# Placement of the unit-table comparison scratch inside the shared `tmp` buffer of the sparse expert dispatch

A Trainium2 kernel in raw Bass, reviewed for correctness before it was run.

## The reference

~~~python
import numpy as np
import jax
import jax.numpy as jnp
def _softmax(x, axis=-1):
    return jax.nn.softmax(x, axis=axis)
def _gelu(x):
    return jax.nn.gelu(x, approximate=True)
def _silu(x):
    return jax.nn.silu(x)
def _sigmoid(x):
    return jax.nn.sigmoid(x)
def _layernorm(x, axis=-1, eps=1e-05):
    m = jnp.mean(x, axis=axis, keepdims=True)
    v = jnp.var(x, axis=axis, keepdims=True)
    return (x - m) / jnp.sqrt(v + eps)
def _scatter_add(tgt, idx, src, axis=0):
    return tgt.at[idx].add(src)
def _segment_sum(src, seg, n):
    return jax.ops.segment_sum(src, seg, n)
kernel_name = 'mk_adaln_ffn_d2_seqx_r4_18578f'
def setup_inputs(seed: int=0):
    np.random.seed(seed)
    _w = jnp.asarray
    def _rec_inputs():
        import jax
        import jax.numpy as jnp
        _rk = jax.random.key(seed)
        x = -0.000125 + 0.9999 * jax.random.normal(jax.random.fold_in(_rk, 1), (64, 64, 256), jnp.float32)
        _lenS = 64 - jax.random.randint(jax.random.fold_in(_rk, 7), (64,), 0, max(1, 64 // 4) + 1, jnp.int32)
        _lenS2 = 64 - jax.random.randint(jax.random.fold_in(_rk, 8), (64,), 0, max(1, 64 // 4) + 1, jnp.int32)
        cond_1024 = -0.00493535 + 1.00056 * jax.random.normal(jax.random.fold_in(_rk, 11), (64, 256), jnp.float32)
        return (x, cond_1024)
    x, cond_1024 = _rec_inputs()
    def _L0_cond_setup():
        import jax, jax.numpy as jnp
        import numpy as np
        import math
        N, T, D, H = (64, 128, 256, 256)
        key = jax.random.key(seed)
        k1, k2, k3, k4 = jax.random.split(key, 4)
        x = jax.random.normal(k1, (N, T, D), dtype=jnp.float32)
        h0 = jax.random.normal(k2, (N, H), dtype=jnp.float32)
        Wx = jax.random.normal(k3, (D, 4 * H), dtype=jnp.float32) / math.sqrt(D)
        Wh = jax.random.normal(k4, (H, 4 * H), dtype=jnp.float32) / math.sqrt(H)
        b = jnp.zeros((4 * H,), dtype=jnp.float32)
        return {'x': x, 'h0': h0, 'Wx': Wx, 'Wh': Wh, 'b': b}
    _L0_cond_all = _L0_cond_setup()
    _L0_cond_in = {k: v for k, v in _L0_cond_all.items() if k in ('Wx', 'Wh', 'b')}
    del _L0_cond_all
    def _L0_ffn_setup():
        import jax, jax.numpy as jnp
        import numpy as np
        BLOCK = 32
        W_BITS = 4
        ACT_BITS = 16
        def act_qdq(x):
            qmax = 2.0 ** (ACT_BITS - 1) - 1.0
            scale = jnp.maximum(jnp.max(jnp.abs(x)) / qmax, 1e-12)
            return jnp.clip(jnp.round(x / scale), -qmax - 1.0, qmax) * scale
        def fixed_qdq_u16(x):
            scale = 1.0 / 65536.0
            return jnp.clip(jnp.round(x / scale), 0.0, 65535.0) * scale
        def lpbq_dequant(w):
            O, I = w.shape
            qmax = 2.0 ** (W_BITS - 1) - 1.0
            wb = w.reshape(O, I // BLOCK, BLOCK)
            s = jnp.maximum(jnp.max(jnp.abs(wb), axis=-1, keepdims=True) / qmax, 1e-12)
            wq = jnp.clip(jnp.round(wb / s), -qmax - 1.0, qmax) * s
            return wq.reshape(O, I)
        key = jax.random.key(seed)
        k1, k2, k3, k4 = jax.random.split(key, 4)
        B, S, H, I = (2, 1024, 256, 768)
        x = jax.random.normal(k1, (B, S, H), jnp.float32)
        w_gate = jax.random.normal(k2, (I, H), jnp.float32) * 0.02
        w_up = jax.random.normal(k3, (I, H), jnp.float32) * 0.02
        w_down = jax.random.normal(k4, (H, I), jnp.float32) * 0.02
        return {'x': x, 'w_gate': w_gate, 'w_up': w_up, 'w_down': w_down}
    _L0_ffn_all = _L0_ffn_setup()
    _L0_ffn_in = {k: v for k, v in _L0_ffn_all.items() if k in ('w_gate', 'w_up', 'w_down')}
    del _L0_ffn_all
    def _L1_cond_setup():
        import jax, jax.numpy as jnp
        import numpy as np
        import math
        N, T, D, H = (64, 128, 256, 256)
        key = jax.random.key(seed)
        k1, k2, k3, k4 = jax.random.split(key, 4)
        x = jax.random.normal(k1, (N, T, D), dtype=jnp.float32)
        h0 = jax.random.normal(k2, (N, H), dtype=jnp.float32)
        Wx = jax.random.normal(k3, (D, H), dtype=jnp.float32) / math.sqrt(D)
        Wh = jax.random.normal(k4, (H, H), dtype=jnp.float32) / math.sqrt(H)
        b = jnp.zeros((H,), dtype=jnp.float32)
        return {'x': x, 'h0': h0, 'Wx': Wx, 'Wh': Wh, 'b': b}
    _L1_cond_all = _L1_cond_setup()
    _L1_cond_in = {k: v for k, v in _L1_cond_all.items() if k in ('Wx', 'Wh', 'b')}
    del _L1_cond_all
    def _L1_ffn_setup():
        import jax, jax.numpy as jnp
        import numpy as np
        D = 256
        H = 512
        E = 8
        TOP_K = 2
        N_SHARED = 1
        B, S = (2, 256)
        key = jax.random.key(seed)
        ks = jax.random.split(key, 12)
        sc = 0.02
        return {'hidden': jax.random.normal(ks[0], (B, S, D), jnp.float32), 'router_w': jax.random.normal(ks[1], (D, E), jnp.float32) * sc, 'router_b': jnp.zeros((E,), jnp.float32), 'sw1': jax.random.normal(ks[2], (D, H), jnp.float32) * sc, 'sb1': jnp.zeros((H,), jnp.float32), 'sw2': jax.random.normal(ks[3], (H, D), jnp.float32) * sc, 'sb2': jnp.zeros((D,), jnp.float32), 'rw1': jax.random.normal(ks[4], (E, D, H), jnp.float32) * sc, 'rb1': jnp.zeros((E, H), jnp.float32), 'rw2': jax.random.normal(ks[5], (E, H, D), jnp.float32) * sc, 'rb2': jnp.zeros((E, D), jnp.float32)}
    _L1_ffn_all = _L1_ffn_setup()
    _L1_ffn_in = {k: v for k, v in _L1_ffn_all.items() if k in ('router_w', 'router_b', 'sw1', 'sb1', 'sw2', 'sb2', 'rw1', 'rb1', 'rw2', 'rb2')}
    del _L1_ffn_all
    return {'x': x, 'cond_1024': cond_1024, 'L0_cond_Wx': _L0_cond_in['Wx'], 'L0_cond_Wh': _L0_cond_in['Wh'], 'L0_cond_b': _L0_cond_in['b'], 'L0_ffn_w_gate': _L0_ffn_in['w_gate'], 'L0_ffn_w_up': _L0_ffn_in['w_up'], 'L0_ffn_w_down': _L0_ffn_in['w_down'], 'L1_cond_Wx': _L1_cond_in['Wx'], 'L1_cond_Wh': _L1_cond_in['Wh'], 'L1_cond_b': _L1_cond_in['b'], 'L1_ffn_router_w': _L1_ffn_in['router_w'], 'L1_ffn_router_b': _L1_ffn_in['router_b'], 'L1_ffn_sw1': _L1_ffn_in['sw1'], 'L1_ffn_sb1': _L1_ffn_in['sb1'], 'L1_ffn_sw2': _L1_ffn_in['sw2'], 'L1_ffn_sb2': _L1_ffn_in['sb2'], 'L1_ffn_rw1': _L1_ffn_in['rw1'], 'L1_ffn_rb1': _L1_ffn_in['rb1'], 'L1_ffn_rw2': _L1_ffn_in['rw2'], 'L1_ffn_rb2': _L1_ffn_in['rb2']}
def reference(x, cond_1024, L0_cond_Wx, L0_cond_Wh, L0_cond_b, L0_ffn_w_gate, L0_ffn_w_up, L0_ffn_w_down, L1_cond_Wx, L1_cond_Wh, L1_cond_b, L1_ffn_router_w, L1_ffn_router_b, L1_ffn_sw1, L1_ffn_sb1, L1_ffn_sw2, L1_ffn_sb2, L1_ffn_rw1, L1_ffn_rb1, L1_ffn_rw2, L1_ffn_rb2):
    import jax
    import jax.numpy as jnp
    def _L0_cond_ref(x, h0, Wx, Wh, b):
        import jax, jax.numpy as jnp
        import numpy as np
        import math
        N, T, D, H = (64, 128, 256, 256)
        Hdim = h0.shape[1]
        xW = jnp.einsum('ntd,dg->ntg', x, Wx) + b
        def step(carry, xw_t):
            prev_h, prev_c = carry
            a = xw_t + prev_h @ Wh
            i = jax.nn.sigmoid(a[:, :Hdim])
            f = jax.nn.sigmoid(a[:, Hdim:2 * Hdim])
            o = jax.nn.sigmoid(a[:, 2 * Hdim:3 * Hdim])
            g = jnp.tanh(a[:, 3 * Hdim:])
            next_c = f * prev_c + i * g
            next_h = o * jnp.tanh(next_c)
            return ((next_h, next_c), next_h)
        c0 = jnp.zeros_like(h0)
        _, hs = jax.lax.scan(step, (h0, c0), jnp.swapaxes(xW, 0, 1))
        return jnp.swapaxes(hs, 0, 1)
    def _L0_ffn_ref(x, w_gate, w_up, w_down):
        import jax, jax.numpy as jnp
        import numpy as np
        BLOCK = 32
        W_BITS = 4
        ACT_BITS = 16
        def act_qdq(x):
            qmax = 2.0 ** (ACT_BITS - 1) - 1.0
            scale = jnp.maximum(jnp.max(jnp.abs(x)) / qmax, 1e-12)
            return jnp.clip(jnp.round(x / scale), -qmax - 1.0, qmax) * scale
        def fixed_qdq_u16(x):
            scale = 1.0 / 65536.0
            return jnp.clip(jnp.round(x / scale), 0.0, 65535.0) * scale
        def lpbq_dequant(w):
            O, I = w.shape
            qmax = 2.0 ** (W_BITS - 1) - 1.0
            wb = w.reshape(O, I // BLOCK, BLOCK)
            s = jnp.maximum(jnp.max(jnp.abs(wb), axis=-1, keepdims=True) / qmax, 1e-12)
            wq = jnp.clip(jnp.round(wb / s), -qmax - 1.0, qmax) * s
            return wq.reshape(O, I)
        x = act_qdq(x)
        up = act_qdq(x @ lpbq_dequant(w_up).T)
        gate = act_qdq(x @ lpbq_dequant(w_gate).T)
        sig = fixed_qdq_u16(jax.nn.sigmoid(gate))
        gate = act_qdq(gate * sig)
        o = act_qdq(gate * up)
        return o @ lpbq_dequant(w_down).T
    def _L1_cond_ref(x, h0, Wx, Wh, b):
        import jax, jax.numpy as jnp
        import numpy as np
        import math
        N, T, D, H = (64, 128, 256, 256)
        xW = jnp.einsum('ntd,dh->nth', x, Wx) + b
        def step(prev_h, xw_t):
            next_h = jnp.tanh(prev_h @ Wh + xw_t)
            return (next_h, next_h)
        _, hs = jax.lax.scan(step, h0, jnp.swapaxes(xW, 0, 1))
        return jnp.swapaxes(hs, 0, 1)
    def _L1_ffn_ref(hidden, router_w, router_b, sw1, sb1, sw2, sb2, rw1, rb1, rw2, rb2):
        import jax, jax.numpy as jnp
        import numpy as np
        D = 256
        H = 512
        E = 8
        TOP_K = 2
        N_SHARED = 1
        B, S = (2, 256)
        b, s, d = hidden.shape
        T = b * s
        flat = hidden.reshape(T, d)
        router_logits = flat @ router_w + router_b
        router_probs = jax.nn.softmax(router_logits, axis=-1)
        topk_probs, topk_idx = jax.lax.top_k(router_probs, TOP_K)
        weights = jnp.zeros_like(router_probs).at[jnp.arange(T)[:, None], topk_idx].add(topk_probs)
        sh = jax.nn.gelu(flat @ sw1 + sb1, approximate=False)
        shared_out = (sh @ sw2 + sb2) / N_SHARED
        h1 = jax.nn.gelu(jnp.einsum('td,edh->teh', flat, rw1) + rb1[None], approximate=False)
        expert_out = jnp.einsum('teh,ehd->ted', h1, rw2) + rb2[None]
        mixed = jnp.einsum('ted,te->td', expert_out, weights)
        return (shared_out + mixed).reshape(b, s, d)
    x = x + _L0_ffn_ref(_L0_cond_ref(x, cond_1024, L0_cond_Wx, L0_cond_Wh, L0_cond_b), L0_ffn_w_gate, L0_ffn_w_up, L0_ffn_w_down)
    x = x + _L1_ffn_ref(_L1_cond_ref(x, cond_1024, L1_cond_Wx, L1_cond_Wh, L1_cond_b), L1_ffn_router_w, L1_ffn_router_b, L1_ffn_sw1, L1_ffn_sb1, L1_ffn_sw2, L1_ffn_sb2, L1_ffn_rw1, L1_ffn_rb1, L1_ffn_rw2, L1_ffn_rb2)
    return x
_drawn_inputs = setup_inputs
def setup_inputs(seed=0):
    import zlib
    import numpy as np
    out = dict(_drawn_inputs(seed))
    spreads = {'L0_cond_b': (0.0, 0.8),
     'L1_cond_b': (0.0, 0.766),
     'L1_ffn_router_b': (0.0, 0.47),
     'L1_ffn_sb1': (0.0, 0.985),
     'L1_ffn_sb2': (0.0, 0.1),
     'L1_ffn_rb1': (0.0, 0.8),
     'L1_ffn_rb2': (0.0, 0.351)}
    factors = {'cond_1024': 7.628,
     'L0_cond_Wx': 8.0,
     'L0_cond_Wh': 8.0,
     'L0_ffn_w_gate': 8.0,
     'L0_ffn_w_up': 8.0,
     'L0_ffn_w_down': 8.0,
     'L1_ffn_rw1': 4.786,
     'L1_ffn_rw2': 4.313}
    for name, (base, spread) in spreads.items():
        noise = np.random.default_rng([zlib.crc32(name.encode()), seed]).standard_normal(out[name].shape)
        drawn = base * np.exp(spread * noise) if base else spread * noise
        out[name] = jnp.asarray(drawn.astype(out[name].dtype))
    for name, factor in factors.items():
        out[name] = (out[name] * factor).astype(out[name].dtype)
    return out
~~~

## The kernel before

This version failed with a data race:

~~~text
RaceCondition: Single-core race (core 0)
WRITE(tmp) without proper synchronization with prior op READ(tmp) which is PE instruction #10586, but this WRITE is only synchronized with PE instructions through #10573.
Prior Instruction I-5096 :  PE Matmult wait:S[w9t_done]>=9 out=[dt.float32@ps_set+2048:[[4096, 128], [1, 256]]] in=[dt.float16@b2_x_set:[[256, 27], [1, 256]], dt.float16@tmp_set+6144:[[8192, 27], [1, 128]]] start_tensor_calc=False stop_tensor_calc=True tile_size=(32, 128) tile_position=(0, 0) 
Current Instruction I-11063 : DVE TensorTensor wait:S[table]>=10 out=[dt.float32@tmp_set+3072:[[4096, 128], [1, 320]]] in=[dt.float32@shape_consts_set+42:[[82, 128], [1, 40], [0, 8]], dt.float32@wt_l_set+552:[[2304, 128], [0, 40], [1, 8]]] op=AluOpType.is_ge  update:S[table]++1
~~~

Parts that the change does not touch are left out, as marked.

~~~python
from contextlib import ExitStack
import concourse.bass as bass
from concourse import mybir
ALU = mybir.AluOpType
ACT = mybir.ActivationFunctionType
AX = mybir.AxisListType
F32 = mybir.dt.float32
F16 = mybir.dt.float16
I16 = mybir.dt.int16
U16 = mybir.dt.uint16
I32 = mybir.dt.int32
U32 = mybir.dt.uint32
ds = bass.ds
P = 128
N = 64
T = 64
D = 256
KD = D // P
SC = KD * N
TILES = T // 2
GATES = 4 * D
I0 = 768
IT = I0 // P
H1 = 512
HT = H1 // P
E = 8
SLOTS = E + 1
SUPERS = 8
SUPER_T = T // SUPERS
GROUP = 3
CH = 4
PAIRS = TILES // 2
NEXT = ((0, 1), (2, 3), (4,), (5,))
BLOCK = 1024
BLOCKS = CH * IT
WBLK = 32
PIECES = 3 * I0 // P
QMAX = 32767.0
TINY = 1e-12
WS = 256.0
BIAS_SLOTS0 = GATES // P
BIAS_SLOTS1 = D // P
GATE_ORDER = [0, 1, 2, 3, 6, 7, 4, 5]
EARLY_FILLS = 2
REGION = T * N
TOP_K = 2
HALVES = 2
UROWS = HALVES * P
UNITS = T * N * TOP_K // UROWS + E
DUMMY = E
ROW = 2 * D + 2 * 2 * SLOTS
W_AT = D
DST_AT = D + SLOTS
RING = 4
NOWHERE = 1.0e6
K_DST, K_LANE, K_BASE, K_UNIT = 0, TILES, TILES + HALVES, TILES + HALVES + E
K_COLS = K_UNIT + UNITS
def mixed_layers(nc, a, rows_dram, pairs_dram, out):
    with ExitStack() as ctx:
        def sb(name, shape, dt):
            return ctx.enter_context(nc.sbuf_tensor(name, shape, dt))
        def sem(name):
            return ctx.enter_context(nc.semaphore(name))
        ps = ctx.enter_context(nc.psum_tensor("ps", [P, 8, 512], F32))
        big = sb("big", [P, BLOCKS * BLOCK], F32)
        big16 = big[:, :].bitcast(F16)
        xn = sb("xn", [P, TILES, D], F32)
        xh = sb("xh", [P, T * SC], F16)
        xl = sb("xl", [P, T * SC], F16)
        xh_v = xh[:, :].rearrange("p (k t n) -> p k t n", k=KD, n=N)
        xl_v = xl[:, :].rearrange("p (k t n) -> p k t n", k=KD, n=N)
        wt_h = sb("wt_h", [P, PIECES, D], F16)
        wt_l = sb("wt_l", [P, PIECES, D], F16)
        rx_h = sb("rx_h", [P, KD * D], F16)
        rx_l = sb("rx_l", [P, KD * D], F16)
        rh_h = sb("rh_h", [P, KD * D], F16)
        rh_l = sb("rh_l", [P, KD * D], F16)
        tmp = sb("tmp", [P, 4096], F32)
        ident = sb("ident", [P, P], F32)
        ones_row = sb("ones_row", [1, P], F32)
        cstate = sb("cstate", [P, 2 * SC], F32)
        r0 = sb("r0", [P, 2, SC], F16)
        sel1 = sb("sel1", [2 * BIAS_SLOTS1, SC], F16)
        braw1 = sb("braw1", [2 * BIAS_SLOTS1, P], F32)
        bhi1 = sb("bhi1", [2 * BIAS_SLOTS1, P], F16)
        brow1 = sb("brow1", [2 * BIAS_SLOTS1, P], F16)
        nlow0 = sb("nlow0", [2 * BIAS_SLOTS0, 1], F32)
        nlow1 = sb("nlow1", [2 * BIAS_SLOTS1, 1], F32)
        nlow2 = sb("nlow2", [3 * SLOTS, 1], F32)
        wr_raw = sb("wr_raw", [P, KD * E], F32)
        wr_h = sb("wr_h", [P, KD * E], F16)
        wr_l = sb("wr_l", [P, KD * E], F16)
        rb_all = sb("rb_all", [P, E], F32)
        b1_n = sb("b1_n", [SLOTS * HT, P], F32)
        b1_t = sb("b1_t", [P, SLOTS * HT], F32)
        b2_raw = sb("b2_raw", [3 * SLOTS, D], F32)
        b2_x = sb("b2_x", [3 * SLOTS, D], F16)
        maxes = sb("maxes", [P, 4, 64], F32)
        colmax = sb("colmax", [P, 8], F32)
        top = sb("top", [1, 8], F32)
        sc = sb("sc", [P, 24], F32)
        blk_s = sb("blk_s", [P, 3, 16], F32)
        mrow = sb("mrow", [P, 16], F32)
        before = sb("before", [P, E, E], F32)
        consts = sb("shape_consts", [P, K_COLS], F32)
        ident16 = sb("ident16", [P, P], F16)
        tri16 = sb("tri16", [P, P], F16)
        ones16 = sb("ones16", [P, P], F16)
        chosen = sb("chosen", [P, 4, E], F16)
        carry = sb("carry", [P, 2, E], F32)
        row_j = sb("row_j", [P, 4, TOP_K], U32)
        w9 = sb("w9", [P, 4, SLOTS], F32)
        w9x = sb("w9x", [P, 4, 3 * SLOTS], F16)
        cond_n = tmp[0:N, 0:D]
        sel0 = tmp[0:2 * BIAS_SLOTS0, 256:512].bitcast(F16)
        braw0 = tmp[0:2 * BIAS_SLOTS0, 512:640]
        bhi0 = tmp[0:2 * BIAS_SLOTS0, 640:704].bitcast(F16)
        brow0 = tmp[0:2 * BIAS_SLOTS0, 704:768].bitcast(F16)
        w9t = tmp[0:3 * SLOTS, 3072:3328].bitcast(F16)
        cmp_a = tmp[:, 3584:3840].rearrange("p (t e j) -> p t e j", e=E, j=E)
        cmp_b = tmp[:, 3840:4096].rearrange("p (t e j) -> p t e j", e=E, j=E)
        hr = cstate[:, SC:2 * SC]
        b2_hi = cstate[0:3 * SLOTS, 0:D // 2].bitcast(F16)
        def part(start, cols):
            return big[:, start:start + cols]
        wx_h = part(0, 1024).bitcast(F16)
        wx_l = part(1024, 1024).bitcast(F16)
        wh_h = part(2048, 1024).bitcast(F16)
        wh_l = part(3072, 1024).bitcast(F16)
        wn = part(4096, PIECES * D).rearrange("p (q c) -> p q c", c=D)
        wx_raw = part(8704, 2048)
        wh_raw = part(10752, 2048)
        rx_raw = part(12800, 512)
        rh_raw = part(13312, 512)
        gc = part(13824, 4 * SC)
        og = part(14336, SC)
        cell = gc[:, 3 * SC:4 * SC]
        igfc = cstate[:, :]
        tc = part(14592, SC)
        hb = part(14720, 2 * SC).bitcast(F16).rearrange("p (s h c) -> p s h c", s=2, h=2)
        xt = part(14976, 512).bitcast(F16).rearrange("p (s h c) -> p s h c", s=2, h=2)
        wd = part(15488, 512)
        w16 = part(16000, 256).bitcast(I16)
        hs = part(16384, T * SC)
        tmp_i = tmp[:, :].bitcast(I16)
        tmp_u = tmp[:, :].bitcast(U16)
        qb = [tmp_i[:, i * BLOCK:(i + 1) * BLOCK] for i in range(2)]
        sq = [tmp_u[:, (2 + i) * BLOCK:(3 + i) * BLOCK] for i in range(2)]
        x2h = [tmp[:, 2048 + 512 * i:2304 + 512 * i].bitcast(F16) for i in range(4)]
        x2l = [tmp[:, 2304 + 512 * i:2560 + 512 * i].bitcast(F16) for i in range(4)]
        xs = tmp[:, 1024:2048].rearrange("p (c d) -> p c d", c=4)
        stage = tmp[:, 0:2048].rearrange("p (m c) -> p m c", m=2)
        hf = [tmp[:, 2048 + 512 * i:2560 + 512 * i] for i in range(2)]
        EXP = 4096
        H1_AT = SLOTS * EXP
        def h1(part_, ht):
            at = H1_AT + part_ * 2048 + ht * 512
            return big16[:, at:at + 512]
        rows = wt_h[:, :, :].rearrange("p q c -> p (q c)")[:, 0:4 * ROW].rearrange("p (t c) -> p t c", c=ROW)
        empty = wt_l[:, :, :].rearrange("p q c -> p (q c)")[:, 0:ROW]
        rows32 = wt_h[:, :, :].rearrange("p q c -> p (q c)")[:, 0:4 * ROW].bitcast(F32).rearrange(
            "p (t c) -> p t c", c=ROW // 2)
        empty32 = empty.bitcast(F32)
        spare = wt_l[:, :, :].rearrange("p q c -> p (q c)").bitcast(F32)[:, 512:]
        count = spare[:, 0:6 * E].rearrange("p (i e) -> p i e", e=E)
        place = spare[:, 48:48 + 4 * E].rearrange("p (t e) -> p t e", e=E)
        place_j = spare[:, 80:80 + 4 * TOP_K * E].rearrange("p (t j e) -> p t j e", j=TOP_K, e=E)
        tiles_i = spare[:, 144:144 + E].bitcast(I32)
        fill_i = spare[:, 152:152 + HALVES * E].bitcast(U32)
        dst_i = spare[:, 176:176 + HALVES * RING].bitcast(U32)
        unit_f = spare[:, 192:192 + 2 * UNITS].rearrange("p (i u) -> p i u", i=2)
        lg, zz, ee, rank = (spare[:, at:at + 4 * E].rearrange("p (t e) -> p t e", e=E) for at in range(384, 512, 4 * E))
        unit_i = spare[:, 512:512 + 2 * UNITS].bitcast(I32).rearrange("p (i u) -> p i u", i=2)
        xr = [xh[:, u * HALVES * ROW:(u + 1) * HALVES * ROW].rearrange("p (h c) -> p h c", h=HALVES) for u in range(RING)]
        xr32 = [xh[:, u * HALVES * ROW:(u + 1) * HALVES * ROW].bitcast(F32).rearrange("p (h c) -> p h c", h=HALVES)
                for u in range(RING)]
        XT = 2 * KD * UROWS
        xrt = [xl[:, u * XT:(u + 1) * XT] for u in range(2)]
        H = HT * UROWS
        h1r = [xl[:, 2 * XT + 2 * u * H:2 * XT + 2 * (u + 1) * H] for u in range(2)]
        hfr = [tmp[:, 2048 + u * H:2048 + (u + 1) * H] for u in range(2)]
        yr = [tmp[:, u * HALVES * D:(u + 1) * HALVES * D] for u in range(RING)]
        reached = tmp[:, 3072:3072 + UNITS * E].rearrange("p (i e) -> p i e", e=E)
        pairs = big[:, 0:SUPERS * 2048].rearrange("p (s t c) -> p s t c", s=SUPERS, t=4)
        block_v = big[:, :].rearrange("p (b c) -> p b c", c=BLOCK)
        d_x0, d_x1, d_cond, d_wx, d_wh, d_b, d_ffn, d_rnn, d_moe_small, d_out = (
            sem(s) for s in ("d_x0", "d_x1", "d_cond", "d_wx", "d_wh", "d_b", "d_ffn", "d_rnn", "d_moe_small", "d_out"))
        d_stage = [sem("d_stage1"), sem("d_stage2")]
        const_step = sem("const_step")
        cond_t = sem("cond_t")
        prep_v = sem("prep_v")
        h_hi = sem("h_hi")
        h_lo = sem("h_lo")
        w0_hi = sem("w0_hi")
        ifg_done, o_done = sem("ifg_done"), sem("o_done")
        ifg_tanh, o_tanh, c_tanh = sem("ifg_tanh"), sem("o_tanh"), sem("c_tanh")
        igfc_done, c_done, hs_done, hmax_done = (
            sem(s) for s in ("igfc_done", "c_done", "hs_done", "hmax_done"))
        x_staged = sem("x_staged")
        x_tr, xt_hi, xt_lo = sem("x_tr"), sem("xt_hi"), sem("xt_lo")
        wq_step = sem("wq_step")
        w_tr, wt_hi_done, wt_lo_done = sem("w_tr"), sem("wt_hi_done"), sem("wt_lo_done")
        m_col, m_row, m_top, m_all, m_step = (sem(s) for s in ("m_col", "m_row", "m_top", "m_all", "m_step"))
        xq_int, xq_hi, xq_lo = sem("xq_int"), sem("xq_hi"), sem("xq_lo")
        pair_done, pair_free_v, pair_free_a = sem("pair_done"), sem("pair_free_v"), sem("pair_free_a")
        gate_max = sem("gate_max")
        gate_q, gate_t, gate_s, gated, gated_max = (
            sem(s) for s in ("gate_q", "gate_t", "gate_s", "gated", "gated_max"))
        up_q, gated_q, prod, prod_max = sem("up_q"), sem("gated_q"), sem("prod"), sem("prod_max")
        o_int, o_hi, o_lo = sem("o_int"), sem("o_hi"), sem("o_lo")
        down, x2_new, x2_hi, x2_lo, x2_tr, x2_out = (
            sem(s) for s in ("down", "x2_new", "x2_hi", "x2_lo", "x2_tr", "x2_out"))
        e_hi, e_lo = sem("e_hi"), sem("e_lo")
        b1_tr, b1_ready = sem("b1_tr"), sem("b1_ready")
        r_sum, r_tanh, r_hi, r_lo = sem("r_sum"), sem("r_tanh"), sem("r_hi"), sem("r_lo")
        d_const, empty_made, d_rows = sem("d_const"), sem("empty_made"), sem("d_rows")
        d_fill = [sem(f"d_fill{e}") for e in range(E)]
        d_super = [sem(f"d_super{i}") for i in range(SUPERS)]
        placed_sum, row_ps, row_copied, row_tail, row_idx, filled = (
            sem(s) for s in ("placed_sum", "row_ps", "row_copied", "row_tail", "row_idx", "filled"))
        table, rows_go, result_go = sem("table"), sem("rows_go"), sem("result_go")
        u_load = [sem(f"u_load{i}") for i in range(RING)]
        u_out = [sem(f"u_out{i}") for i in range(RING)]
        u_tr, u_xt, u_up, u_gelu, u_hi, u_lo, u_down, u_y, u_dst = (
            sem(s) for s in ("u_tr", "u_xt", "u_up", "u_gelu", "u_hi", "u_lo", "u_down", "u_y", "u_dst"))
        summed = sem("summed")
        up1, gelu, split_hi, split_lo, down1, added = (
            sem(s) for s in ("up1", "gelu", "split_hi", "split_lo", "down1", "added"))
        route, route_step, route_z, route_e, w9_done, w9_tr, w9t_done, route_c, carried = (
            sem(s) for s in ("route", "route_step", "route_z", "route_e", "w9_done", "w9_tr", "w9t_done", "route_c", "carried"))
        CONSTS = 9
        PREP_X = 17
        PREP0 = 21
        PREP1 = PREP0 + 6
        ROUTE_STEPS = 19
        TABLE_STEPS = 17
        (C_SH, C_IH, C_U, C_SG, C_IG, C_SGH, C_SG16, C_S2, C_F2, C_SU, C_ISU, C_FU, C_S3, C_F3, C_OUT,
         C_T1, C_T2, C_T3, C_T4, C_R) = range(20)
        def col(c):
            return sc[:, c:c + 1]
        def w0_parts():
            for hi, lo, raw, scale in ((wx_h, wx_l, wx_raw, WS), (wh_h, wh_l, wh_raw, WS / 2)):
                hv, lv, rv = (v.rearrange("p (k c) -> p k c", k=KD) for v in (hi, lo, raw))
                for c0, c1, f in ((0, 3 * D, 0.5), (3 * D, 4 * D, 1.0)):
                    yield hv[:, :, c0:c1], lv[:, :, c0:c1], rv[:, :, c0:c1], scale * f
        x_dram, out_dram = a["x"], out
        block = ctx.enter_context(nc.Block())
        @block.sync
        def _(sp):
            sp.dma_start(cond_n[:, :], a["cond_1024"]).then_inc(d_cond, 16)
            first = TILES // 8
            for j0, j1, s in ((0, first, d_x0), (first, TILES, d_x1)):
                for tt in range(2):
                    sp.dma_start(xn[tt * N:(tt + 1) * N, j0:j1, :],
                                 x_dram.rearrange("n (j tt) d -> tt n j d", tt=2)[tt, :, j0:j1, :]).then_inc(s, 16)
                if j0 == 0:
                    for dst, name, done in ((wx_raw, "L0_cond_Wx", d_wx), (wh_raw, "L0_cond_Wh", d_wh)):
                        sp.dma_start(dst.rearrange("p (k c) -> p k c", k=KD),
                                     a[name].rearrange("(k p) c -> p k c", p=P)).then_inc(done, 16)
                    b0 = a["L0_cond_b"].rearrange("(g c) -> g c", c=P)
                    b1 = a["L1_cond_b"].rearrange("(g c) -> g c", c=P)
                    for half in range(2):
                        at = half * BIAS_SLOTS0
                        sp.dma_start(braw0[at:at + 4, :], b0[0:4, :]).then_inc(d_b, 16)
                        sp.dma_start(braw0[at + 4:at + 6, :], b0[6:8, :]).then_inc(d_b, 16)
                        sp.dma_start(braw0[at + 6:at + 8, :], b0[4:6, :]).then_inc(d_b, 16)
                        at = half * BIAS_SLOTS1
                        sp.dma_start(braw1[at:at + BIAS_SLOTS1, :], b1).then_inc(d_b, 16)
            sp.dma_start(wn[:, 0:IT, :], a["L0_ffn_w_gate"].rearrange("(q p) c -> p q c", p=P)).then_inc(d_ffn, 16)
            sp.dma_start(wn[:, IT:2 * IT, :], a["L0_ffn_w_up"].rearrange("(q p) c -> p q c", p=P)).then_inc(d_ffn, 16)
            sp.dma_start(wn[:, 2 * IT:3 * IT, :].rearrange("p (o s) c -> p o (s c)", o=KD),
                         a["L0_ffn_w_down"].rearrange("(o p) c -> p o c", p=P)).then_inc(d_ffn, 16)
            for dst, name in ((rx_raw, "L1_cond_Wx"), (rh_raw, "L1_cond_Wh")):
                sp.dma_start(dst.rearrange("p (k c) -> p k c", k=KD),
                             a[name].rearrange("(k p) c -> p k c", p=P)).then_inc(d_rnn, 16)
            sp.dma_start(wr_raw[:, :].rearrange("p (k c) -> p k c", k=KD),
                         a["L1_ffn_router_w"].rearrange("(k p) c -> p k c", p=P)).then_inc(d_rnn, 16)
            sp.dma_start(rb_all[:, :], a["L1_ffn_router_b"].rearrange("(a e) -> a e", a=1).broadcast_to([P, E])).then_inc(d_rnn, 16)
            sp.dma_start(consts[:, :], a["consts"]).then_inc(d_const, 16)
            sp.dma_start(b1_n[0:E * HT, :], a["L1_ffn_rb1"].rearrange("e (h c) -> (e h) c", c=P)).then_inc(d_moe_small, 16)
            sp.dma_start(b1_n[E * HT:SLOTS * HT, :], a["L1_ffn_sb1"].rearrange("(h c) -> h c", c=P)).then_inc(d_moe_small, 16)
            for g in range(0, 3 * SLOTS, SLOTS):
                sp.dma_start(b2_raw[g:g + E, :], a["L1_ffn_rb2"]).then_inc(d_moe_small, 16)
                sp.dma_start(b2_raw[g + E:g + SLOTS, :], a["L1_ffn_sb2"].rearrange("(a c) -> a c", a=1)
                             ).then_inc(d_moe_small, 16)
            w1_v = a["L1_ffn_rw1"].rearrange("e (k p) c -> p e k c", p=P)
            w2_v = a["L1_ffn_rw2"].rearrange("e (k p) c -> p e k c", p=P)
            st1 = stage[:, 0, :].rearrange("p (k c) -> p k c", k=KD)
            st2 = stage[:, 1, :].rearrange("p (k c) -> p k c", k=HT)
            sp.wait_ge(o_lo, BLOCKS)
            for q in range(SLOTS):
                e = (q + E) % SLOTS
                s1 = w1_v[:, e] if e < E else a["L1_ffn_sw1"].rearrange("(k p) c -> p k c", p=P)
                s2 = w2_v[:, e] if e < E else a["L1_ffn_sw2"].rearrange("(k p) c -> p k c", p=P)
                for m, (dst, src) in enumerate(((st1, s1), (st2, s2))):
                    if q:
                        sp.wait_ge(e_lo, 2 * q + m - 1)
                    sp.dma_start(dst, src).then_inc(d_stage[m], 16)
            sp.wait_ge(d_rows, 16 * (TOP_K * TILES + 1))
            sp.wait_ge(table, TABLE_STEPS)
            def load(i, u):
                tile = sp.value_load(unit_i[0:1, 1, ds(i, 1)], min_val=0, max_val=E * REGION // UROWS + DUMMY - 1)
                sp.dma_start(xr[u].bitcast(I16), rows_dram.rearrange("(a h p) c -> p a h c", h=HALVES, p=P)[
                    :, ds(tile, 1), :, :].rearrange("p a h c -> p (a h) c")).then_inc(u_load[u], 16)
            def refill(g, u):
                sp.wait_ge(u_dst, RING * g + u - RING + 1)
                load(RING * g + u, u)
            for i in range(E):
                sp.wait_ge(d_fill[i], 16 * HALVES)
                if i < RING:
                    load(i, i)
                else:
                    refill(i // RING, i % RING)
            with sp.Fori(E // RING, UNITS // RING) as g:
                for u in range(RING):
                    refill(g, u)
            sp.wait_ge(u_down, UNITS)
            sp.wait_ge(u_y, UNITS)
            for u in range(RING):
                sp.wait_ge(u_out[u], 16 * HALVES * (UNITS // RING))
            for s in range(SUPERS):
                for tt in range(2):
                    sp.dma_start(pairs[tt * N:(tt + 1) * N, s, :, :],
                                 pairs_dram.rearrange("(n j tt two) d -> tt n j (two d)", tt=2, two=2, n=N)[
                                     tt, :, 4 * s:4 * s + 4, :]).then_inc(d_super[s], 16)
            for s in range(SUPERS):
                sp.wait_ge(summed, 2 * s + 2)
                for tt in range(2):
                    sp.dma_start(out_dram.rearrange("n (j tt) d -> tt n j d", tt=2)[tt, :, 4 * s:4 * s + 4, :],
                                 xn[tt * N:(tt + 1) * N, 4 * s:4 * s + 4, :]).then_inc(d_out, 16)
            sp.wait_ge(d_out, 16 * 2 * SUPERS)
        @block.gpsimd
        def _(pool):
            n = 0
            def step(ins):
                nonlocal n
                n += 1
                ins.then_inc(const_step, 1)
                pool.wait_ge(const_step, n)
            step(pool.memset(ident[:, :], 0.0))
            step(pool.affine_select(out=ident[:, :], in_=ident[:, :], compare_op=ALU.not_equal, fill=1.0,
                                    base=0, pattern=[[-1, P]], channel_multiplier=1))
            pool.memset(ones_row[:, :], 1.0).then_inc(const_step, 1)
            n += 1
            pool.wait_ge(d_x0, 32)
            for slot in range(2):
                pool.tensor_copy(xs[:, slot, :], xn[:, slot, :]).then_inc(x_staged, 1)
            step(pool.memset(before[:, :, :], 1.0))
            step(pool.affine_select(out=before[:, :, :], in_=before[:, :, :], compare_op=ALU.is_gt, fill=0.0,
                                    base=0, pattern=[[1, E], [-1, E]], channel_multiplier=0))
            step(pool.tensor_copy(ident16[:, :], ident[:, :]))
            step(pool.memset(ones16[:, :], 1.0))
            step(pool.memset(tri16[:, :], 1.0))
            step(pool.affine_select(out=tri16[:, :], in_=tri16[:, :], compare_op=ALU.is_gt, fill=0.0, base=0,
                                    pattern=[[1, P]], channel_multiplier=-1))
            assert n == CONSTS, n
            pool.wait_ge(d_x1, 32)
            with pool.Fori(1, TILES // 2) as i:
                for slot in range(2):
                    pool.wait_ge(x_tr, 2 * i + slot - 1)
                    pool.tensor_copy(xs[:, slot, :], xn[:, ds(2 * i + slot, 1), :].rearrange("p a c -> p (a c)")
                                     ).then_inc(x_staged, 1)
            pool.wait_ge(down, PAIRS)
            pool.memset(empty[:, :], 0.0).then_inc(empty_made, 1)
            pool.wait_ge(empty_made, 1)
            pool.memset(empty32[:, DST_AT:DST_AT + SLOTS], NOWHERE).then_inc(empty_made, 1)
            pool.memset(rows32[:, :, DST_AT + E:DST_AT + SLOTS], NOWHERE).then_inc(empty_made, 1)
            pool.wait_ge(empty_made, 3)
            pool.dma_start(rows_dram.rearrange("(a p) c -> p a c", p=P)[:, E * REGION // P:, :],
                           empty.bitcast(I16).unsqueeze(1).broadcast_to([P, DUMMY * HALVES, ROW])).then_inc(d_rows, 16)
            def to_rows(src, index, done):
                pool.indirect_dma_start(rows_dram[:, :], bass.IndirectOffsetOnAxis(index, 0), src, None,
                                        bounds_check=E * REGION - 1, oob_is_err=False).then_inc(done, 16)
            with pool.Fori(0, SUPERS) as s:
                pool.wait_ge(row_idx, s + 1)
                pool.wait_ge(row_tail, 2 * s + 2)
                pool.wait_ge(row_copied, 2 + 2 * s + 2)
                pool.sem_inc(rows_go, 1)
                for tt in range(4):
                    for j in range(TOP_K):
                        to_rows(rows[:, tt, :].bitcast(I16), row_j[:, tt, j:j + 1], d_rows)
            pool.wait_ge(filled, HALVES)
            for e in range(E):
                for h in range(HALVES):
                    to_rows(empty.bitcast(I16), fill_i[:, h * E + e:h * E + e + 1], d_fill[e])
            with pool.Fori(0, UNITS // RING) as g:
                for u in range(RING):
                    pool.wait_ge(u_y, RING * g + u + 1)
# ... lines 389 to 396 left out
        def _(pe):
# ... lines 398 to 729 left out
            units(0, False)
            with pe.Fori(1, UNITS // RING - 1) as g:
                units(g, False)
            units(UNITS // RING - 1, True)
        @block.scalar
        def _(act):
# ... lines 736 to 916 left out
            units(0, False)
            with act.Fori(1, UNITS // RING - 1) as g:
                units(g, False)
            units(UNITS // RING - 1, True)
        @block.vector
        def _(dve):
# ... lines 923 to 1273 left out
            def unit_table():
# ... lines 1275 to 1280 left out
                cnt, till, lim, over, first, end = (count[:, i, :] for i in range(6))
                unit = consts[:, K_UNIT:K_UNIT + UNITS]
                dve.wait_ge(carried, SUPERS + 1)
                dve.wait_ge(w9_tr, SUPERS)
# ... lines 1285 to 1298 left out
                row(dve.tensor_tensor(end, first, till, ALU.add))
                row(dve.tensor_tensor(reached, unit.unsqueeze(2).broadcast_to([P, UNITS, E]),
                                      end.unsqueeze(1).broadcast_to([P, UNITS, E]), ALU.is_ge))
                row(dve.tensor_reduce(unit_f[:, 0, :], reached, AX.X, ALU.add))
                row(dve.tensor_tensor(reached, reached, till.unsqueeze(1).broadcast_to([P, UNITS, E]), ALU.mult))
                row(dve.tensor_reduce(unit_f[:, 1, :], reached, AX.X, ALU.add))
                row(dve.tensor_copy(unit_i[:, 0, :], unit_f[:, 0, :]))
                row(dve.scalar_tensor_tensor(out=unit_f[:, 0, :], in0=unit_f[:, 0, :], scalar=REGION / UROWS, in1=unit,
# ... lines 1307 to 1342 left out
            units(0, False)
            with dve.Fori(1, UNITS // RING - 1) as g:
                units(g, False)
            units(UNITS // RING - 1, True)
            for s in range(SUPERS):
                dve.wait_ge(d_super[s], 32)
# ... lines 1349 to 1352 left out
_INS = ['x', 'cond_1024', 'L0_cond_Wx', 'L0_cond_Wh', 'L0_cond_b', 'L0_ffn_w_gate', 'L0_ffn_w_up', 'L0_ffn_w_down',
        'L1_cond_Wx', 'L1_cond_Wh', 'L1_cond_b', 'L1_ffn_router_w', 'L1_ffn_router_b', 'L1_ffn_sw1', 'L1_ffn_sb1',
        'L1_ffn_sw2', 'L1_ffn_sb2', 'L1_ffn_rw1', 'L1_ffn_rb1', 'L1_ffn_rw2', 'L1_ffn_rb2']
def kernel(**inputs):
# ... lines 1357 to 1362 left out
    for name in _INS:
        v = _np.ascontiguousarray(inputs[name])
        arrays[f"in_{name}"] = v
        args[name] = nc.dram_tensor(f"in_{name}", v.shape, _mybir.dt.from_np(v.dtype), kind="ExternalInput").ap()
# ... lines 1367 to 1370 left out
    k[:, K_BASE:K_BASE + E] = REGION * _np.arange(E)
    k[:, K_UNIT:] = _np.arange(UNITS)
    arrays["consts"] = k
    args["consts"] = nc.dram_tensor("consts", k.shape, F32, kind="ExternalInput").ap()
    rows = nc.dram_tensor("rows", (E * REGION + DUMMY * UROWS, ROW), I16, kind="Internal").ap()
    pairs = nc.dram_tensor("pairs", (TOP_K * T * N, D), F32, kind="Internal").ap()
    out = nc.dram_tensor("out_0", (N, T, D), F32, kind="ExternalOutput").ap()
# ... lines 1378 to 1381 left out
~~~

## The change

The kernel packs each expert's routed rows into 256-row units. A small Vector-engine table gives every unit its expert and its tile in `rows_dram`, built from a units-by-experts comparison called `reached`. The table is built while the Tensor engine still runs the last super's shared-expert matmuls, which read the transposed routing weights `w9t` from `tmp`. The change places `reached` directly behind `w9t`, so the table can be built during those matmuls without an extra wait.

~~~diff
--- before.py
+++ after.py
@@ -179,9 +179,9 @@
         H = HT * UROWS
         h1r = [xl[:, 2 * XT + 2 * u * H:2 * XT + 2 * (u + 1) * H] for u in range(2)]
         hfr = [tmp[:, 2048 + u * H:2048 + (u + 1) * H] for u in range(2)]
         yr = [tmp[:, u * HALVES * D:(u + 1) * HALVES * D] for u in range(RING)]
-        reached = tmp[:, 3072:3072 + UNITS * E].rearrange("p (i e) -> p i e", e=E)
+        reached = tmp[:, 3328:3328 + UNITS * E].rearrange("p (i e) -> p i e", e=E)
         pairs = big[:, 0:SUPERS * 2048].rearrange("p (s t c) -> p s t c", s=SUPERS, t=4)
         block_v = big[:, :].rearrange("p (b c) -> p b c", c=BLOCK)
         d_x0, d_x1, d_cond, d_wx, d_wh, d_b, d_ffn, d_rnn, d_moe_small, d_out = (
             sem(s) for s in ("d_x0", "d_x1", "d_cond", "d_wx", "d_wh", "d_b", "d_ffn", "d_rnn", "d_moe_small", "d_out"))
~~~

## The check

The check is the build for the chip, then a run in the instruction-level simulator with its race detector on. The run must end, and the outputs must be finite and agree with the reference within bounds. The ways it can end:

A. it passes
B. a data race: two accesses to the same memory (SBUF, PSUM or DRAM) that nothing orders, a PSUM bank conflict among them
C. a semaphore race: a wait that different increments can meet, or an increment or clear that is not ordered with a wait and can change what the wait sees
D. deadlock or hang: instructions wait on each other for ever, whether the build finds the cycle, the simulator stops, or the run times out
E. NaN or inf turns up in an output or on the way
F. wrong values: finite, but they differ from the reference by more than the check allows
G. a read of memory that was never written or still holds another tile's data, or an access out of bounds
H. the build refuses the kernel: no space, an operand or instruction that the hardware rules do not allow, or a check of the builder such as low-precision accumulation
I. the chip stops the program with an error

## The review, before the run

**Sizes.** `UNITS` = 64·64·2/256 + 8 = 40, so `reached` takes 320 fp32 columns. It moves from 3072..3392 to 3328..3648 and stays inside the 4096 columns of `tmp`.

**The reported race.** `w9t = tmp[0:3 * SLOTS, 3072:3328]` is read by PE #10586 and by the bias matmuls of the remaining tiles. The new range starts exactly at 3328, so no column is shared. The overlap is gone for every tile of the last super, not just the one reported.

**New overlaps, by column.**
- `cmp_a` (3584..3840) now shares 3584..3648 with `reached`. The Pool block is fully visible and never touches it. A broadcast compare scratch of this shape should belong to the routing steps on DVE. Those steps precede `unit_table`, which waits `carried >= SUPERS + 1`. The ranks reduced from it feed `carried`, so its last read should be complete. If the hidden table steps borrow it, the write to `reached` still carries `table >= 10`, which covers all ten earlier steps.
- `x2l[2]` (3328..3584) and the start of `x2h[3]` (3584..3648) belong to layer 0's output. PE consumes them long before #10573, and the message says DVE is already ordered through that instruction. Their writers are ordered through PE.
- `hfr[1]` (3072..4096) covered the old range too. Its unit-1 write should follow that unit's up matmul, which needs a load. SP issues loads only after `sp.wait_ge(table, TABLE_STEPS)`, so every read of `reached` is over.
- `hf` ends at 3072. `stage` and `yr` end at 2048. Neither touches the new range.

**Same-engine hazards.** The Trainium skill's VectorE page says the pipeline drain does not make a read-after-write safe. The reported instruction both waits on and increments `table`. Seven steps from `reached` onward, added to ten before, give `TABLE_STEPS` = 17.

**Loads into `xr` over `xh`.** The four slots take 4·2·548 = 4384 fp16 columns, which includes super 7's k=0 columns. PE #10574..#10585 is twelve matmuls, which fits four hidden tiles times three hi/lo products of one down output. The last up matmuls reading `xh` then precede #10573, and `table` covers them. Row transposes are covered by `row_copied`, Pool and `d_rows`.

**Counts.**
- `d_rows`: one fill plus 8·4·2 = 64 scatters gives 65·16 = 1040, equal to `16 * (TOP_K * TILES + 1)`.
- `d_fill[e]`: two scatters each, against `16 * HALVES`.
- `u_out`: ten units per slot with two scatters each gives 320, as waited.
- `refill` on trip g, slot u waits for unit 4(g−1)+u, the previous user of the slot.

**Table values.** The first reduction counts finished experts, and the second sums their tiles. A dummy unit reaches at most 128 + 39 − 32 = 135, which equals the `max_val` in `value_load`. `rows_dram` has exactly those eight dummy tiles. The move changes no shape or dtype, and `reached` is fully written before it is read.

**Fills.** Unit i < 8 waits only `d_fill[0..i]`. If the hidden table steps give an empty expert no tile, an empty early expert could make unit i belong to a later one. That matters only if the unit is also that expert's partial last tile, which is unlikely.

**Least trust.** The code behind the old failure point deserves the least trust: the unit pipeline on PE, ACT and DVE, with its `xrt`, `h1r`, `hfr` and `yr` rings and its PSUM banks. It is left out, and the earlier run stopped before its race checks were complete. The `cmp_a` overlap comes second, because its uses are hidden as well.

Chances: A 66%, B 17%, C 4%, D 3%, E 1%, F 6%, G 2%, H 1%, I 0%.

Forecast: A

## The result

The version passed the check.

## Why

Two runs decide this. The version before failed with a race between `reached` and `w9t`. The version after differs in one line and passes with the race detector on. The overlap therefore caused the failure, and the move introduces no race that the detector saw.

**`reached` against `w9t`.** The tool message gives the PE read as `dt.float16@tmp_set+6144:[[8192, 27], [1, 128]]`. Element 6144 in fp16 is fp32 column 3072, and 128 fp16 elements fill 64 columns, so that read covers 3072..3136. The old write covered 320 columns from 3072. No wait ordered the two, since the write was synchronized with PE only through #10573.

`w9t = tmp[0:3 * SLOTS, 3072:3328]` holds four such pieces. `reached = tmp[:, 3328:3328 + UNITS * E]` starts at the first column after the last piece. The fix works by address, not by a wait, so PE may still be reading `w9t` while DVE builds the table.

**The end of the range.** `UNITS` is 40 and `E` is 8, so the tile ends at column 3648 of 4096.

**Other views of the same columns.** `cmp_a` shares 3584..3648, `x2l[2]` shares 3328..3584 and `x2h[3]` shares 3584..3648. Their uses lie in parts left out. `reached` is written late: after `dve.wait_ge(carried, SUPERS + 1)` and `dve.wait_ge(w9_tr, SUPERS)`, and, by the tool message, at `table` >= 10. In the passing run the race detector reported none of these overlaps. That does not show which wait orders them.

**`hfr[1]`, columns 3072..4096.** It overlapped the old place too. SP issues no unit load before `sp.wait_ge(table, TABLE_STEPS)`, with `TABLE_STEPS` = 17. The compare into `reached` waits for 10, so it is the eleventh step, and the second reduction, its last reader among the printed steps, is the fourteenth. A write to `hfr[1]` that depends on a loaded unit therefore comes after every such read.

**Values.** The compare, the two reductions and the multiply keep their shapes and dtypes. `reached` is written in full before it is read.

**Slips that could break it (not run).**
- A start at 3264 would cover the last 64 columns of `w9t`. If PE reads the pieces in order, that read comes after #10586, and the same kind of race would be back.
- A start above 3776 would run past column 4096.
- An SP wait on `table` of less than 14 would remove the wait on which the `hfr[1]` argument rests. The loads also wait for `d_fill`, which follows `filled`, and the lines that raise `filled` are hidden, so whether a race would follow is open. A wait of 14 is not enough either, since the table that SP reads through `unit_i` has 17 steps.

**What the evidence does not settle.** The earlier run stopped at its first race, so only the passing run speaks for the unit pipeline on PE, ACT and DVE, most of which is left out. The fill ordering for an empty early expert is open: unit i below 8 waits only for `d_fill[0]` to `d_fill[i]`. The inputs of the passing run may never reach that case.

## On a chip

No chip run is shown. By the Trainium skill's ScalarE page, activation functions are table fits with an error budget per function, and nothing shown says whether the simulator reproduces those fits, so agreement with the reference on a chip stays open.

## The review in hindsight

The forecast was right. The step that decided it was "The new range starts exactly at 3328, so no column is shared", followed by a walk over the other views of `tmp` on those columns.

At least two statements claim more than the printed code shows. The review says "The Pool block is fully visible and never touches it." Lines 389 to 396 are left out directly after `pool.wait_ge(u_y, RING * g + u + 1)`, so the tail of the Pool block is hidden. The count "ten units per slot with two scatters each" depends on the same lines. It should have been stated as inferred from `sp.wait_ge(u_out[u], 16 * HALVES * (UNITS // RING))`. Neither slip changed the outcome.

The PE argument that twelve matmuls fit the hi/lo products of one down output was also a guess about hidden lines. The review admitted that the unit pipeline was unseen and gave B 17%, which suits an earlier run that had stopped at its first race.

## What to carry to other kernels

When scratch moves inside a hand-carved buffer to escape a race, convert every view of that buffer to one element size and list all views that touch the new range, not only the one in the message. For each, find the wait that puts its last use before the new write, and the new range's last read before the next writer. A run that stops at its first race says nothing about the code behind it, so check that code afresh.
